# A change to a kernel

A Trainium2 kernel in raw Bass. Each change is traced through the code before it is run; then its result is given, and at the end why.

## The inputs

From the reference program:

~~~python
kernel_name = 'mk_rec_standalone_d1_rec_r8_b88c2e'
~~~

The reference program's inputs, by name, type and shape:

~~~text
r_user: int32 [2048, 1]
r_item: int32 [2048, 3]
r_rec_his: int32 [2048, 200, 3]
L0_rec_table_user: float32 [6250, 64]
L0_rec_table_i1: float32 [1000, 32]
L0_rec_table_i2: float32 [1000, 32]
L0_rec_table_i3: float32 [1000, 32]
L0_rec_w_att1: float32 [36, 384]
L0_rec_b_att1: float32 [36]
L0_rec_w_att2: float32 [1, 36]
L0_rec_b_att2: float32 [1]
L0_rec_w1: float32 [200, 256]
L0_rec_b1: float32 [200]
L0_rec_a1: float32 [200]
L0_rec_g1: float32 [200]
L0_rec_be1: float32 [200]
L0_rec_w2: float32 [80, 200]
L0_rec_b2: float32 [80]
L0_rec_a2: float32 [80]
L0_rec_g2: float32 [80]
L0_rec_be2: float32 [80]
L0_rec_w3: float32 [1, 80]
L0_rec_b3: float32 [1]
~~~

## The kernel

This version passes the check below. Parts that the changes do not touch are left out, as marked.

~~~python
from contextlib import ExitStack
import concourse.bass as bass
from concourse import mybir
F32 = mybir.dt.float32
BF16 = mybir.dt.bfloat16
I32 = mybir.dt.int32
U32 = mybir.dt.uint32
ALU = mybir.AluOpType
ACT = mybir.ActivationFunctionType
AX = mybir.AxisListType
FEAT = (1, 2, 0)
def build(nc, r_user, r_item, r_his, table_user, table_i1, table_i2, table_i3, w_att1, b_att1,
          w_att2, b_att2, w1, b1, a1, g1, be1, w2, b2, a2, g2, be2, w3, b3, out):
    B, HIST, NF = r_his.shape
    V, D = table_i1.shape
    VU, DU = table_user.shape
    HID = w_att1.shape[0]
    H1, H2 = w1.shape[0], w2.shape[0]
    tables = (table_i1, table_i2, table_i3)
    E = NF * D
    EPS = 1e-8
    ROUND = 1.5 * 2.0 ** 23
    POS = HIST // 2
    HI, LO = 40, 25
    MID = LO // 2
    FAR = 2.0 ** 100
    HB = 8
    LP = LO + 1
    HJ, U, W = HB + NF * HI, NF * LP, NF * LO
    TILE, HALF = 128, 64
    TILES = B // TILE
    STEPS = 16
    SLOTS = 32
    PER = 16
    MH = H1 // 2
    ROUNDS = ((0, 4), (4, 8), (8, 12), (12, 16), (16, 19), (19, 22), (22, 25))
    NR = len(ROUNDS)
    assert HI * LO == V and HJ <= 128 and STEPS * 8 == TILE and 2 * POS == HIST
    with ExitStack() as ctx:
        def sb(name, shape, dt=F32):
            return ctx.enter_context(nc.sbuf_tensor(name, shape, dt))
        def pb(name, shape, dt=F32):
            return ctx.enter_context(nc.psum_tensor(name, shape, dt))
        def sem(name):
            return ctx.enter_context(nc.semaphore(name))
        scoretab_flat = sb("scoretab", [128, 2 * NF * HALF * 3 * LO], BF16)
        scoretab = scoretab_flat[:, :].rearrange("p (h j b k v) -> p h j b k v", h=2, j=NF, b=HALF, k=3)
        scores_b = sb("scores_b", [HJ, TILE, 3, LO], BF16)
        wsum_ring = sb("wsum_ring", [128, 2, W, TILE // 4])
        weightsum = sb("weightsum", [128, 4, LO, TILE // 4])
        onehot_hi = sb("onehot_hi", [POS, 4, PER, HJ], BF16)
        onehot_lo = sb("onehot_lo", [POS, 2, PER, NF, LP], BF16)
        scaled_lo = sb("scaled_lo", [POS, 2, PER, 3, U], BF16)
        hiT = sb("hiT", [128, 2, 8 * POS + 128 - POS], BF16)
        score_j = sb("score_j", [POS, 2, PER, NF])
        score_2 = sb("score_2", [POS, PER])
        score = sb("score", [POS, PER])
        score_m = sb("score_m", [POS, PER])
        score_r = sb("score_r", [POS, PER])
        parts = sb("parts", [POS, 2, PER, 3, 2], BF16)
        digits = sb("digits", [POS, 2, 2, 2 * HALF, NF, 2], BF16)
        lo_terms = sb("lo_terms", [POS, 2, NF, 2, 2 * HALF], BF16)
        far_rows = sb("far_rows", [1, 3, LO], BF16)
        far = sb("far", [HB, NF, LO], BF16)
        keep = sb("keep", [POS, 2, 2 * HALF])
# ... lines 66 to 73 left out
        identb = sb("identb", [128, 128], BF16)
# ... lines 75 to 93 left out
        userT = sb("userT", [DU, TILE])
# ... lines 95 to 103 left out
        par1 = sb("par1", [MH, 4, 2])
        par2 = sb("par2", [H2, 4])
        b3s = sb("b3s", [1, 1])
        x1 = sb("x1", [MH, 2, B])
        stats = sb("stats", [128, 3, 4, 6])
        mv = sb("mv", [128, 3, 2])
        dice = sb("dice", [128, 3, 8])
        probs = table_blk[0:1, :, :, :].rearrange("p l j e -> p (l j e)")[:, 0:B]
        tail1 = scoretab_flat[0:MH, :].bitcast(F32)
        gate1 = tail1[:, 0:2 * B].rearrange("p (m b) -> p m b", m=2)
        norm1 = tail1[:, 2 * B:4 * B].rearrange("p (m b) -> p m b", m=2)
        tail2 = wsum_ring[0:H2, :, :, :].rearrange("p a u b -> p (a u b)")
        x2, gate2 = tail2[:, 0:B], tail2[:, B:2 * B]
        norm2 = weightsum[0:H2, :, :, :].rearrange("p a l b -> p (a l b)")[:, 0:B]
        sel = pb("sel", [128, 4, 512])
        hiT_ps = pb("hiT_ps", [128, 1024], BF16)
        wsum_ps = pb("wsum_ps", [128, 512])
        acc = pb("acc", [128, 512])
        misc = pb("misc", [128, 512])
        weights_in = sem("weights_in")
# ... lines 124 to 141 left out
        keep_ready = sem("keep_ready")
        hi_ready = sem("hi_ready")
        lo_ready = sem("lo_ready")
        hiT_full = sem("hiT_full")
        hiT_copied = sem("hiT_copied")
        sel_full = sem("sel_full")
        lo_rows_ready = sem("lo_rows_ready")
        far_made = sem("far_made")
# ... lines 150 to 155 left out
        wsum_full = sem("wsum_full")
        wsum_copied = sem("wsum_copied")
        scoretab_zero = sem("scoretab_zero")
        scoretab_clear = sem("scoretab_clear")
        scoretab_in = [sem(f"scoretab_in{c}") for c in range(8)]
        weightsum_in = sem("weightsum_in")
        split_full = sem("split_full")
        split_copied = sem("split_copied")
        task_full = sem("task_full")
        task_copied = sem("task_copied")
        dve_tail = sem("dve_tail")
        dve_tail_pre = sem("dve_tail_pre")
# ... lines 168 to 176 left out
        out_done = sem("out_done")
        def hi_first(j):
            return HB + j * HI
        prologue = (["attw"] + [("tableT", i) for i in range(7)] + [("digit", 1, 0), ("digit", 0, 0), "item", "query",
                                                                    "w1T", "w1uT", "w2T"])
        DIGITS0 = prologue.index(("digit", 0, 0)) + 1
        ITEM0 = prologue.index("item") + 1
        QUERY0 = prologue.index("query") + 1
        def bank(seq):
            b = sel[:, seq % 4, :] if isinstance(seq, int) and seq < len(prologue) else misc[:, :]
            return b, b.bitcast(BF16)
        def split_bank(first, r):
            banks = [acc[:, :], misc[:, :], wsum_ps[:, :]] + [sel[:, i, :] for i in range(4)]
            n = ROUNDS[r][1] - ROUNDS[r][0]
            return (banks[r] if first else acc[:, :])[:, 0:n * TILE].rearrange("p (b l) -> p b l", l=n)
        FIN = ["finish", "layer1"]
        PARTS = 11
        FIN_SLOT = 7
        EVERY = {0: "item", 1: "query", 2: ("digit", 1, 1), 3: ("digit", 0, 1), FIN_SLOT + PARTS - 1: "finish",
                 FIN_SLOT + PARTS: "layer1", 19: "userT", 20: ("digit", 1, 0), 21: ("digit", 0, 0)}
        IN_FIRST = {s: w for s, w in EVERY.items() if w not in FIN}
        IN_LAST = {s: w for s, w in EVERY.items() if w not in ("item", "query", ("digit", 1, 0), ("digit", 0, 0))}
        def tasks_of(t):
            if isinstance(t, int) and t == 0:
                return IN_FIRST
            return IN_LAST if isinstance(t, int) and t == TILES - 1 else EVERY
        def tasks_start(t):
            if isinstance(t, int) and t == 0:
                return len(prologue)
            return (t - 1) * len(EVERY) + (len(prologue) + len(IN_FIRST))
        def task_before(t, slot):
            return tasks_start(t) + sorted(tasks_of(t)).index(slot)
        LAST_FIN = tasks_start(TILES - 1) + len(IN_LAST)
        CHUNK = TILE // 8
        split_at = {}
        for r, (l0, l1) in enumerate(ROUNDS):
            for piece in ("first", "rest", 1, 2) if l1 - l0 == 4 else ("all", 1, 2):
                split_at[4 + len(split_at)] = (r, piece)
        SPLIT_DONE = 3 * NR
        LAG = 4
        N_SMALL = 2 * NF + 1 + 3 + 8
        EARLY = 3
        RUN = 7
# ... lines 220 to 223 left out
        def _(sp):
            def await_ge(signal, value):
                sp.wait_ge(signal, value)
                if not isinstance(value, int):
                    sp.sem_inc(sp_passed, 1)
# ... lines 229 to 248 left out
            def load_rows(h):
                await_ge(digits_b_ready, 2 * h)
                sp.dma_start(raw[:, :], his_rows[bass.ds(h * 2 * HALF, 2 * HALF), :]).then_inc(raw_in, 16)
            def place_scores(t, c):
                await_ge(split_copied, SPLIT_DONE * (t + 1))
                if isinstance(t, int) and t == 0:
                    sp.wait_ge(scoretab_zero, c // 4 + 1)
                else:
                    await_ge(sel_full, SLOTS * t - (SLOTS - 4 * c - 4))
                hb, rows = c // 4, slice(c % 4 * CHUNK, (c % 4 + 1) * CHUNK)
                for j in range(NF):
                    r = slice(hi_first(j), hi_first(j) + HI)
                    sp.dma_start(scoretab[r, hb, j, rows, :, :].rearrange("p b k v -> p (b k v)"),
                                 scores_b[r, c * CHUNK:(c + 1) * CHUNK, :, :].rearrange("p b k v -> p (b k v)")
                                 ).then_inc(scoretab_in[c], 16)
            def collect_sums(t, w):
                k = 4 * t + w
                await_ge(wsum_copied, 8 * k + 8)
                if not (isinstance(k, int) and k < 1):
                    await_ge(weightsum_in, NF * 16 * k)
                if w == 0 and not (isinstance(t, int) and t == 0):
                    await_ge(task_full, task_before(t, FIN_SLOT + PARTS - 1) + 1)
                for j in range(NF):
                    r = slice(hi_first(j) if j else 0, hi_first(j) + HI)
                    sp.dma_start(weightsum[r, w, :, :].rearrange("p l b -> p (l b)"),
                                 wsum_ring[r, w % 2, j * LO:(j + 1) * LO, :].rearrange("p l b -> p (l b)")
                                 ).then_inc(weightsum_in, 16)
            def tile(t, last=False):
                for c in range(4, 8):
                    place_scores(t, c)
                if not last:
                    load_rows(2 * t + 2)
                if not (isinstance(t, int) and t == 0):
                    collect_sums(t - 1, 3)
                collect_sums(t, 0)
                if not last:
                    load_rows(2 * t + 3)
                collect_sums(t, 1)
                collect_sums(t, 2)
                if not last:
                    for c in range(4):
                        place_scores(t + 1, c)
            load_rows(1)
            for c in range(4):
                place_scores(0, c)
            tile(0)
            with sp.Fori(1, TILES - 1) as t:
                tile(t)
            tile(TILES - 1, last=True)
            collect_sums(TILES - 1, 3)
            sp.wait_ge(head_copied, 8)
            sp.dma_start(out.rearrange("(o b) -> o b", o=1), probs).then_inc(out_done, 16)
            sp.wait_ge(out_done, 16)
# ... lines 302 to 304 left out
            def await_ge(signal, value):
                pool.wait_ge(signal, value)
                if not isinstance(value, int):
                    pool.sem_inc(pool_passed, 1)
# ... lines 309 to 355 left out
            def step(t, n, last=False):
                split(t, n)
                if n == 1 and not last:
                    await_ge(task_full, task_before(t, 0) + 1)
                    copy_item_ids(t + 2, 2 * t + 3)
                    gather_items((0,))
                if n == 2 and not last:
                    gather_items((1, 2))
                if n == 3:
                    if not (isinstance(t, int) and t == 0):
                        await_ge(task_full, tasks_start(t) - 2)
                    gather_users(t, 2 * t + (3 if last else 4))
# ... lines 368 to 405 left out
        def _(pe):
            def await_ge(signal, value):
                pe.wait_ge(signal, value)
                if not isinstance(value, int):
                    pe.sem_inc(pe_passed, 1)
            def hi_columns(s4, g):
                return onehot_hi[:, s4, g, :]
            def transpose_hi(t, s):
                k = t * SLOTS + s
                pe.wait_ge(hi_ready, t * STEPS + s // 2 + 1)
                pe.wait_ge(lo_rows_ready, t * STEPS + s // 2 + 1)
                if not (isinstance(k, int) and k < 1):
                    pe.wait_ge(hiT_copied, k)
                for c in range(8):
                    mm = pe.transpose(hiT_ps[:, c * POS:(c + 1) * POS],
                                      hi_columns((s // 2) % 4, (s % 2) * 8 + c),
                                      identb[0:POS, 0:POS])
                mm.then_inc(hiT_full, 1)
            def read_scores(t, s):
                k = t * SLOTS + s
                pe.wait_ge(hiT_copied, k + 1)
                if s % 4 == 0:
                    pe.wait_ge(scoretab_in[s // 4], (t + 1) * (NF * 16))
                if not (isinstance(k, int) and k < 2):
                    pe.wait_ge(score_ready, k - 1)
                for c in range(8):
                    b = (s % 16) * 4 + c // 2
                    o = sel[:, 2 * (s % 2) + c // 4, (c % 4) * W:(c % 4 + 1) * W].rearrange("p (j v) -> p j v", j=NF)
                    rows = hiT[0:HJ, s % 2, c * POS:c * POS + 128]
                    for i in range(3):
                        mm = pe.matmul(o, rows, scoretab[0:HJ, s // 16, :, b, i, :],
                                       start=(i == 0), stop=(i == 2))
                mm.then_inc(sel_full, 1)
            def add_scores(t, s):
                k = t * SLOTS + s
                n = s // 2
                pe.wait_ge(scaled_ready, t * STEPS + n + 1)
                if not (isinstance(k, int) and k < 1):
                    pe.wait_ge(wsum_copied, k)
                for b in range(4):
                    for i in range(6):
                        g = (s % 2) * 8 + 2 * b + i // 3
                        mm = pe.matmul(wsum_ps[:, b * W:(b + 1) * W].rearrange("p (j v) -> p j v", j=NF), hi_columns(n % 4, g),
                                       scaled_lo[:, n % 2, g, i % 3, :].rearrange("p (j v) -> p j v", j=NF)[:, :, 0:LO],
                                       start=(i == 0), stop=(i == 5))
                mm.then_inc(wsum_full, 1)
# ... lines 452 to 467 left out
            def task(what, seq, t, part=0, parts_n=1):
# ... lines 469 to 519 left out
                    mm = pe.matmul(misc[0:E + 1, 0:TILE], mapq[:, :], item_now[:, :], start=True, stop=True)
                elif name == "finish":
                    if part == 0:
                        await_ge(weightsum_in, (t + 1) * (4 * NF * 16))
                    for lo in share(range(LO)):
                        mm = pe.matmul(misc[0:E, 0:TILE].rearrange("p (w b) -> p w b", w=4),
                                       table_blk[:, lo, :, :].rearrange("p j e -> p (j e)"),
                                       weightsum[0:HJ, :, lo, :], start=(lo == 0), stop=(lo == LO - 1))
                elif name == "userT":
# ... lines 529 to 540 left out
                    mm.then_inc(task_full, 1)
            def slot(t, s, last=False):
                read_scores(t, s)
                if s < SLOTS - 1:
                    transpose_hi(t, s + 1)
                elif not last:
                    transpose_hi(t + 1, 0)
                here = tasks_of(t)
                if FIN_SLOT <= s < FIN_SLOT + PARTS:
                    end = FIN_SLOT + PARTS - 1
# ... lines 551 to 557 left out
                    elif what == "layer1":
                        of = t - 1
                    task(what, task_before(t, s), of)
                if s in split_at and not last:
                    r, piece = split_at[s]
                    if r == 0 and piece == "first":
                        await_ge(task_copied, task_before(t, 1) + 1)
                    split_piece(r, piece, SPLIT_DONE * (t + 1) + (3 * r + (piece if piece in (1, 2) else 0)))
                if s >= LAG:
                    add_scores(t, s - LAG)
                elif not (isinstance(t, int) and t == 0):
                    add_scores(t - 1, s - LAG + SLOTS)
            pe.wait_ge(const_ready, 1)
            for seq, what in enumerate(prologue):
                task(what, seq, 0)
# ... lines 573 to 578 left out
                    if stage == 1 and r == 0:
                        pe.wait_ge(const_ready, 2)
                    split_piece(r, stage if stage else "all", NR * (stage - 1) + r + 1 if stage else 0, first=True)
            transpose_hi(0, 0)
            pe.wait_ge(split_copied, 3 * NR)
            for s in range(SLOTS):
                slot(0, s)
# ... lines 586 to 607 left out
        def _(act):
# ... lines 609 to 626 left out
                act.dma_start(par2[:, i:i + 1], v.rearrange("(p o) -> p o", o=1)).then_inc(small_in, 16)
                n_small += 1
            assert n_small == N_SMALL
            def copy_hiT(t, s):
                k = t * SLOTS + s
                act.wait_ge(hiT_full, k + 1)
                if not (isinstance(k, int) and k < 2):
                    act.wait_ge(sel_full, k - 1)
                act.activation(hiT[:, s % 2, 0:8 * POS], hiT_ps[:, 0:8 * POS], ACT.Copy).then_inc(hiT_copied, 1)
            def copy_sums(t, s):
                act.wait_ge(wsum_full, t * SLOTS + s + 1)
                k = t * 4 + s // 8
                if s % 8 == 0 and not (isinstance(k, int) and k < 2):
                    act.wait_ge(weightsum_in, NF * 16 * (k - 1))
                act.activation(wsum_ring[:, (s // 8) % 2, :, 4 * (s % 8):4 * (s % 8) + 4]
                               .rearrange("p u b -> p b u"),
                               wsum_ps[:, 0:4 * W].rearrange("p (b u) -> p b u", b=4), ACT.Copy
                               ).then_inc(wsum_copied, 1)
            def split_copy(r, stage, full, first=False):
                act.wait_ge(split_full, full)
                act.activation(scores_b[:, :, stage, slice(*ROUNDS[r])], split_bank(first, r), ACT.Copy
                               ).then_inc(split_copied, 1)
            def task(what, seq, t):
# ... lines 650 to 667 left out
                elif name == "digit":
# ... lines 669 to 675 left out
                    ins = act.activation(digits[:, hb, kind, :, :, :].rearrange("p g j d -> p j g d"),
                                         src.rearrange("p (j g) -> p j g", j=NF).unsqueeze(3)
                                         .to_broadcast([POS, NF, 2 * HALF, 2]), ACT.Copy)
                    if kind == 0:
                        for i, f in enumerate((ACT.Copy, ACT.Square)):
                            ins = act.activation(lo_terms[:, hb, :, i, :], src.rearrange("p (j g) -> p j g", j=NF), f)
                elif name == "item":
                    if not (isinstance(t, int) and t <= 1):
                        act.activation(item_prev[:, :], item_last[:, :], ACT.Copy).then_inc(item_kept, 1)
# ... lines 685 to 693 left out
                elif name == "userT":
                    ins = act.activation(userT[:, :], misc[0:DU, 0:TILE], ACT.Copy)
                elif name == "layer1":
                    for m in range(2):
                        ins = act.activation(x1[:, m, bass.ds(t * TILE, TILE)], misc[0:MH, m * TILE:(m + 1) * TILE],
                                             ACT.Identity, bias=par1[:, 0, m:m + 1])
                ins.then_inc(task_copied, 1)
            def lo_rows(t, n):
                k = t * STEPS + n
                hb, g0 = n // 8, (n % 8) * PER
                if n in (0, 8):
                    if isinstance(t, int) and t == 0 and n == 0:
                        act.wait_ge(task_copied, DIGITS0)
                    elif n == 0:
                        act.wait_ge(task_copied, tasks_start(t))
                    else:
                        act.wait_ge(task_copied, task_before(t, 3) + 1)
                if not (isinstance(k, int) and k < 4):
                    act.wait_ge(wsum_full, 2 * k - 6)
                act.activation(onehot_hi[:, n % 4, :, 1:1 + 2 * NF],
                               lo_terms[:, hb, :, :, g0:g0 + PER].rearrange("p j s q -> p q (j s)"), ACT.Copy
                               ).then_inc(lo_rows_ready, 1)
            def slot(t, s, last=False):
                if s < SLOTS - 1:
                    copy_hiT(t, s + 1)
                elif not last:
                    copy_hiT(t + 1, 0)
                if s % 2 == 0 and s < SLOTS - 2:
                    lo_rows(t, s // 2 + 1)
                elif s % 2 == 0 and not last:
                    lo_rows(t + 1, 0)
                here = tasks_of(t)
                if s in here:
                    what = here[s]
# ... lines 728 to 734 left out
                    copy_sums(t, s - LAG)
                elif not (isinstance(t, int) and t == 0):
                    copy_sums(t - 1, s - LAG + SLOTS)
                if s in split_at and split_at[s][1] != "first" and not last:
                    r, piece = split_at[s]
                    stage = piece if piece in (1, 2) else 0
                    if r == 0 and stage == 0:
                        for c in range(8):
                            act.wait_ge(scoretab_in[c], (t + 1) * (NF * 16))
                    split_copy(r, stage, SPLIT_DONE * (t + 1) + (3 * r + stage + 1))
            act.wait_ge(blk_zero, 2)
            for seq, what in enumerate(prologue[:QUERY0]):
                task(what, seq, 0)
            act.wait_ge(small_in, 16 * N_SMALL)
            for seq in range(QUERY0, len(prologue)):
                task(prologue[seq], seq, 0)
            for stage in range(3):
                for r in range(NR):
                    split_copy(r, stage, NR * stage + r + 1, first=True)
            lo_rows(0, 0)
            copy_hiT(0, 0)
            for s in range(SLOTS):
                slot(0, s)
            with act.Fori(1, TILES - 1) as t:
# ... lines 759 to 793 left out
        def _(dve):
            def onehot_high(t, n):
                k = t * STEPS + n
                hb, g0 = n // 8, (n % 8) * PER
                if n == 0:
                    dve.wait_ge(task_copied, DIGITS0 - 1 if isinstance(t, int) and t == 0 else tasks_start(t) - 1)
                elif n == 8:
                    dve.wait_ge(task_copied, task_before(t, 2) + 1)
                if not (isinstance(k, int) and k < 4):
                    dve.wait_ge(wsum_full, 2 * k - 6)
                dve.tensor_tensor(onehot_hi[:, n % 4, :, HB:].rearrange("p g (j v d) -> p g j v d", j=NF, d=2),
                                  digits[:, hb, 1, g0:g0 + PER, :, :].unsqueeze(3)
                                  .to_broadcast([POS, PER, NF, HI // 2, 2]),
                                  iota_hi[:, :].rearrange("p (v d) -> p v d", d=2).unsqueeze(1).unsqueeze(1)
                                  .to_broadcast([POS, PER, NF, HI // 2, 2]),
                                  ALU.is_equal).then_inc(hi_ready, 1)
# ... lines 810 to 824 left out
            def pick(t, s):
                k = t * SLOTS + s
                n = s // 2
                g0 = (s % 2) * 8
                dve.wait_ge(sel_full, k + 1)
                dve.tensor_reduce(score_j[:, n % 2, g0:g0 + 8, :].rearrange("p (q c) j -> p q (c j)", q=2),
                                  sel[0:POS, 2 * (s % 2):2 * (s % 2) + 2, 0:4 * W].rearrange("p q (c v) -> p q c v", v=LO),
                                  AX.X, ALU.max).then_inc(score_ready, 1)
            def scale(t, n):
                k = t * STEPS + n
                dve.wait_ge(lo_ready, k + 1)
                dve.wait_ge(parts_ready, k + 1)
                if not (isinstance(k, int) and k < 2):
                    dve.wait_ge(wsum_full, 2 * k - 2)
                ins = dve.tensor_tensor(
                    scaled_lo[:, n % 2, :, :, :].rearrange("p q i (u d) -> p (q i) u d", d=2),
                    onehot_lo[:, n % 2, :, :, :].rearrange("p q j v -> p q (j v)").unsqueeze(2)
                    .to_broadcast([POS, PER, 3, U]).rearrange("p q i (u d) -> p q i u d", d=2),
                    parts[:, n % 2, :, :, :].rearrange("p q i d -> p (q i) d").unsqueeze(2)
                    .to_broadcast([POS, 3 * PER, U // 2, 2]), ALU.mult)
                ins.then_inc(scaled_ready, 1)
# ... lines 846 to 877 left out
                    dve.tensor_tensor(digits_b[:, 0, :], raw_f[:, :], digit_f, ALU.subtract
                                      ).then_inc(digits_b_ready, 1)
            def step(t, n, last=False):
                if n < STEPS - 1:
                    onehot_high(t, n + 1)
                elif not last:
                    onehot_high(t + 1, 0)
                pick(t, 2 * n)
                onehot_low(t, n)
                pick(t, 2 * n + 1)
                if n == 5:
# ... lines 889 to 891 left out
                if 3 <= n <= 7 and not last:
                    make_digits(2 * t + 2, n - 3, task_before(t, 3) + 1)
                if 11 <= n <= 15 and not last:
                    make_digits(2 * t + 3, n - 11, task_before(t, 21) + 1)
                if n > 0:
                    scale(t, n - 1)
                elif not (isinstance(t, int) and t == 0):
# ... lines 899 to 904 left out
            dve.memset(far[:, :, :], 0.0).then_inc(far_zero, 1)
            dve.wait_ge(far_zero, 1)
            dve.memset(far_rows[:, 2, :], -FAR).then_inc(far_made, 1)
            dve.memset(hiT[:, :, 8 * POS:], 0.0).then_inc(dve_tail_pre, 1)
            dve.memset(onehot_hi[:, :, :, 0:1], 1.0)
            dve.memset(onehot_hi[:, :, :, HB - 1:HB], 0.0).then_inc(dve_tail_pre, 1)
            dve.memset(tableT[E:E + 1, :, :], 0.0).then_inc(dve_tail_pre, 1)
            dve.memset(item_now[E:E + 1, :], 1.0)
            dve.wait_ge(dve_tail_pre, 5)
# ... lines 914 to 931 left out
                                          far[:, j, :].unsqueeze(1).to_broadcast([HB, HALF, LO]))
                ins.then_inc(scoretab_zero, 1)
            dve.wait_ge(const_ready, 3)
            onehot_high(0, 0)
            for op in range(5):
                make_digits(1, op, DIGITS0)
            make_keep(0, 0)
            for n in range(STEPS):
                step(0, n)
            with dve.Fori(1, TILES - 1) as t:
                for n in range(STEPS):
                    step(t, n)
            dve.wait_ge(task_copied, task_before(4 * EARLY, FIN_SLOT + PARTS) + 1)
            for m in range(2):
                for q in range(EARLY):
                    dve.bn_stats(stats[0:MH, m, q, :], x1[:, m, q * 512:(q + 1) * 512])
            for n in range(STEPS):
                step(TILES - 1, n, last=True)
            scale(TILES - 1, STEPS - 1)
            tail_n = [5]
            def chain(ins):
                tail_n[0] += 1
                ins.then_inc(dve_tail_pre, 1)
                dve.wait_ge(dve_tail_pre, tail_n[0])
# ... lines 956 to 992 left out
_INS = ['r_user', 'r_item', 'r_rec_his', 'L0_rec_table_user', 'L0_rec_table_i1', 'L0_rec_table_i2',
# ... lines 994 to 996 left out
def kernel(**inputs):
# ... lines 998 to 1002 left out
    for name in _INS:
        a = np.ascontiguousarray(inputs[name])
        arrays[f"in_{name}_dram"] = a
        args.append(nc.dram_tensor(f"in_{name}_dram", a.shape, mybir.dt.from_np(a.dtype), kind="ExternalInput").ap())
    rows = inputs["r_user"].shape[0]
    out = nc.dram_tensor("out_0_dram", (rows,), F32, kind="ExternalOutput").ap()
# ... lines 1009 to 1012 left out
~~~

## The check

Each version is built for the chip and then run in the instruction-level simulator with its race detector on. The run must end, and the outputs must be finite and agree with the reference within bounds. A version can fail by a data race, a semaphore race, a deadlock, NaN or inf, wrong values, a read of memory that it has not written, or a refusal by the build. The simulator fills memory that was never written with NaN and refuses most reads of bytes that still belong to an earlier tile.

## Change 1, to the kernel above

~~~diff
--- before.py
+++ after.py
@@ -21,6 +21,7 @@
     EPS = 1e-8
     ROUND = 1.5 * 2.0 ** 23
     POS = HIST // 2
+    POSP = 112
     HI, LO = 40, 25
     MID = LO // 2
     FAR = 2.0 ** 100
@@ -32,6 +33,7 @@
     STEPS = 16
     SLOTS = 32
     PER = 16
+    RING = 6
     MH = H1 // 2
     ROUNDS = ((0, 4), (4, 8), (8, 12), (12, 16), (16, 19), (19, 22), (22, 25))
     NR = len(ROUNDS)
@@ -45,13 +47,14 @@
             return ctx.enter_context(nc.semaphore(name))
         scoretab_flat = sb("scoretab", [128, 2 * NF * HALF * 3 * LO], BF16)
         scoretab = scoretab_flat[:, :].rearrange("p (h j b k v) -> p h j b k v", h=2, j=NF, b=HALF, k=3)
-        scores_b = sb("scores_b", [HJ, TILE, 3, LO], BF16)
+        scores_flat = sb("scores_b", [HJ, TILE * 3 * LO], BF16)
+        scores_b = scores_flat[:, :].rearrange("p (b k v) -> p b k v", k=3, v=LO)
         wsum_ring = sb("wsum_ring", [128, 2, W, TILE // 4])
         weightsum = sb("weightsum", [128, 4, LO, TILE // 4])
-        onehot_hi = sb("onehot_hi", [POS, 4, PER, HJ], BF16)
+        onehot_hi = sb("onehot_hi", [POSP, RING, PER, HJ], BF16)
         onehot_lo = sb("onehot_lo", [POS, 2, PER, NF, LP], BF16)
         scaled_lo = sb("scaled_lo", [POS, 2, PER, 3, U], BF16)
-        hiT = sb("hiT", [128, 2, 8 * POS + 128 - POS], BF16)
+        hiT = sb("hiT", [128, 2, PER * POSP + 128 - POSP], BF16)
         score_j = sb("score_j", [POS, 2, PER, NF])
         score_2 = sb("score_2", [POS, PER])
         score = sb("score", [POS, PER])
@@ -59,7 +62,6 @@
         score_r = sb("score_r", [POS, PER])
         parts = sb("parts", [POS, 2, PER, 3, 2], BF16)
         digits = sb("digits", [POS, 2, 2, 2 * HALF, NF, 2], BF16)
-        lo_terms = sb("lo_terms", [POS, 2, NF, 2, 2 * HALF], BF16)
         far_rows = sb("far_rows", [1, 3, LO], BF16)
         far = sb("far", [HB, NF, LO], BF16)
         keep = sb("keep", [POS, 2, 2 * HALF])
@@ -104,11 +106,13 @@
         par1 = sb("par1", [MH, 4, 2])
         par2 = sb("par2", [H2, 4])
         b3s = sb("b3s", [1, 1])
-        x1 = sb("x1", [MH, 2, B])
+        x1_tile = sb("x1_tile", [MH, 2, TILE])
+        x1_rows = nc.dram_tensor("x1_rows", [MH, 2, B], F32).ap()
         stats = sb("stats", [128, 3, 4, 6])
         mv = sb("mv", [128, 3, 2])
         dice = sb("dice", [128, 3, 8])
         probs = table_blk[0:1, :, :, :].rearrange("p l j e -> p (l j e)")[:, 0:B]
+        x1 = scores_flat[0:MH, 0:4 * B].bitcast(F32).rearrange("p (m b) -> p m b", m=2)
         tail1 = scoretab_flat[0:MH, :].bitcast(F32)
         gate1 = tail1[:, 0:2 * B].rearrange("p (m b) -> p m b", m=2)
         norm1 = tail1[:, 2 * B:4 * B].rearrange("p (m b) -> p m b", m=2)
@@ -116,8 +120,7 @@
         x2, gate2 = tail2[:, 0:B], tail2[:, B:2 * B]
         norm2 = weightsum[0:H2, :, :, :].rearrange("p a l b -> p (a l b)")[:, 0:B]
         sel = pb("sel", [128, 4, 512])
-        hiT_ps = pb("hiT_ps", [128, 1024], BF16)
-        wsum_ps = pb("wsum_ps", [128, 512])
+        wsum_ps = pb("wsum_ps", [128, 2, 512])
         acc = pb("acc", [128, 512])
         misc = pb("misc", [128, 512])
         weights_in = sem("weights_in")
@@ -142,8 +145,10 @@
         keep_ready = sem("keep_ready")
         hi_ready = sem("hi_ready")
         lo_ready = sem("lo_ready")
-        hiT_full = sem("hiT_full")
-        hiT_copied = sem("hiT_copied")
+        hiT_in = [sem(f"hiT_in{i}") for i in range(2)]
+        rim_zero = sem("rim_zero")
+        x1_out = sem("x1_out")
+        x1_in = sem("x1_in")
         sel_full = sem("sel_full")
         lo_rows_ready = sem("lo_rows_ready")
         far_made = sem("far_made")
@@ -157,7 +162,7 @@
         wsum_copied = sem("wsum_copied")
         scoretab_zero = sem("scoretab_zero")
         scoretab_clear = sem("scoretab_clear")
-        scoretab_in = [sem(f"scoretab_in{c}") for c in range(8)]
+        scoretab_in = [sem(f"scoretab_in{c}") for c in range(4)]
         weightsum_in = sem("weightsum_in")
         split_full = sem("split_full")
         split_copied = sem("split_copied")
@@ -177,6 +182,12 @@
         out_done = sem("out_done")
         def hi_first(j):
             return HB + j * HI
+        def ring_slot(n):
+            return n % 5 if n < STEPS - 1 else RING - 1
+        def sums_before(k, n):
+            return 2 * k - (8 if 5 <= n < STEPS - 1 else 10 if n < 5 else 2 * STEPS - 2)
+        def ring_used(k, n):
+            return not isinstance(k, int) or sums_before(k, n) > 0
         prologue = (["attw"] + [("tableT", i) for i in range(7)] + [("digit", 1, 0), ("digit", 0, 0), "item", "query",
                                                                     "w1T", "w1uT", "w2T"])
         DIGITS0 = prologue.index(("digit", 0, 0)) + 1
@@ -186,12 +197,12 @@
             b = sel[:, seq % 4, :] if isinstance(seq, int) and seq < len(prologue) else misc[:, :]
             return b, b.bitcast(BF16)
         def split_bank(first, r):
-            banks = [acc[:, :], misc[:, :], wsum_ps[:, :]] + [sel[:, i, :] for i in range(4)]
+            banks = [acc[:, :], misc[:, :], wsum_ps[:, 0, :]] + [sel[:, i, :] for i in range(4)]
             n = ROUNDS[r][1] - ROUNDS[r][0]
             return (banks[r] if first else acc[:, :])[:, 0:n * TILE].rearrange("p (b l) -> p b l", l=n)
         FIN = ["finish", "layer1"]
-        PARTS = 11
-        FIN_SLOT = 7
+        PARTS = 9
+        FIN_SLOT = 8
         EVERY = {0: "item", 1: "query", 2: ("digit", 1, 1), 3: ("digit", 0, 1), FIN_SLOT + PARTS - 1: "finish",
                  FIN_SLOT + PARTS: "layer1", 19: "userT", 20: ("digit", 1, 0), 21: ("digit", 0, 0)}
         IN_FIRST = {s: w for s, w in EVERY.items() if w not in FIN}
@@ -207,13 +218,14 @@
         def task_before(t, slot):
             return tasks_start(t) + sorted(tasks_of(t)).index(slot)
         LAST_FIN = tasks_start(TILES - 1) + len(IN_LAST)
-        CHUNK = TILE // 8
+        CHUNK = TILE // 4
         split_at = {}
         for r, (l0, l1) in enumerate(ROUNDS):
             for piece in ("first", "rest", 1, 2) if l1 - l0 == 4 else ("all", 1, 2):
                 split_at[4 + len(split_at)] = (r, piece)
         SPLIT_DONE = 3 * NR
-        LAG = 4
+        LAG = 5
+        AHEAD = 2
         N_SMALL = 2 * NF + 1 + 3 + 8
         EARLY = 3
         RUN = 7
@@ -249,13 +261,22 @@
             def load_rows(h):
                 await_ge(digits_b_ready, 2 * h)
                 sp.dma_start(raw[:, :], his_rows[bass.ds(h * 2 * HALF, 2 * HALF), :]).then_inc(raw_in, 16)
+            def turn_hi(t, n):
+                k = t * STEPS + n
+                await_ge(hi_ready, k + 1)
+                await_ge(lo_rows_ready, k + 1)
+                if not (isinstance(k, int) and k < 2):
+                    await_ge(sel_full, 2 * k - 2)
+                sp.dma_start(hiT[:, n % 2, 0:PER * POSP].rearrange("p (g l) -> p g l", g=PER),
+                             onehot_hi[:, ring_slot(n), :, :].rearrange("p g h -> p (g h)"), transpose=True
+                             ).then_inc(hiT_in[n % 2], 16)
             def place_scores(t, c):
                 await_ge(split_copied, SPLIT_DONE * (t + 1))
                 if isinstance(t, int) and t == 0:
-                    sp.wait_ge(scoretab_zero, c // 4 + 1)
+                    sp.wait_ge(scoretab_zero, c // 2 + 1)
                 else:
-                    await_ge(sel_full, SLOTS * t - (SLOTS - 4 * c - 4))
-                hb, rows = c // 4, slice(c % 4 * CHUNK, (c % 4 + 1) * CHUNK)
+                    await_ge(sel_full, SLOTS * t - (SLOTS - 8 * c - 8))
+                hb, rows = c // 2, slice(c % 2 * CHUNK, (c % 2 + 1) * CHUNK)
                 for j in range(NF):
                     r = slice(hi_first(j), hi_first(j) + HI)
                     sp.dma_start(scoretab[r, hb, j, rows, :, :].rearrange("p b k v -> p (b k v)"),
@@ -273,23 +294,42 @@
                     sp.dma_start(weightsum[r, w, :, :].rearrange("p l b -> p (l b)"),
                                  wsum_ring[r, w % 2, j * LO:(j + 1) * LO, :].rearrange("p l b -> p (l b)")
                                  ).then_inc(weightsum_in, 16)
+            def keep_x1(t):
+                await_ge(task_copied, task_before(t + 1, FIN_SLOT + PARTS) + 1)
+                sp.dma_start(x1_rows[:, :, bass.ds(t * TILE, TILE)], x1_tile[:, :, :]).then_inc(x1_out, 16)
             def tile(t, last=False):
-                for c in range(4, 8):
-                    place_scores(t, c)
-                if not last:
-                    load_rows(2 * t + 2)
-                if not (isinstance(t, int) and t == 0):
-                    collect_sums(t - 1, 3)
-                collect_sums(t, 0)
-                if not last:
-                    load_rows(2 * t + 3)
-                collect_sums(t, 1)
-                collect_sums(t, 2)
-                if not last:
-                    for c in range(4):
-                        place_scores(t + 1, c)
+                for n in range(STEPS):
+                    if n + AHEAD < STEPS:
+                        turn_hi(t, n + AHEAD)
+                    elif not last:
+                        turn_hi(t + 1, n + AHEAD - STEPS)
+                    if n == 0:
+                        place_scores(t, 3)
+                    if n in (1, 9) and not last:
+                        load_rows(2 * t + 2 + n // 9)
+                    if n == 2 and not (isinstance(t, int) and t == 0):
+                        collect_sums(t - 1, 3)
+                    if n == 8:
+                        collect_sums(t, 0)
+                    if n == 10:
+                        collect_sums(t, 1)
+                    if n == 11 and not last and not (isinstance(t, int) and t == 0):
+                        keep_x1(t - 1)
+                    if n == 11 and last:
+                        sp.wait_ge(x1_out, 16 * (TILES - 2))
+                        sp.wait_ge(scoretab_in[3], TILES * NF * 16)
+                        sp.dma_start(x1[:, :, 0:(TILES - 2) * TILE], x1_rows[:, :, 0:(TILES - 2) * TILE]).then_inc(x1_in, 16)
+                    if n == 14 and not last:
+                        place_scores(t + 1, 0)
+                    if n == 14:
+                        collect_sums(t, 2)
+                    if n == 15 and not last:
+                        place_scores(t + 1, 1)
+                        place_scores(t + 1, 2)
             load_rows(1)
-            for c in range(4):
+            for n in range(AHEAD):
+                turn_hi(0, n)
+            for c in range(3):
                 place_scores(0, c)
             tile(0)
             with sp.Fori(1, TILES - 1) as t:
@@ -409,29 +449,20 @@
                 if not isinstance(value, int):
                     pe.sem_inc(pe_passed, 1)
             def hi_columns(s4, g):
-                return onehot_hi[:, s4, g, :]
-            def transpose_hi(t, s):
-                k = t * SLOTS + s
-                pe.wait_ge(hi_ready, t * STEPS + s // 2 + 1)
-                pe.wait_ge(lo_rows_ready, t * STEPS + s // 2 + 1)
-                if not (isinstance(k, int) and k < 1):
-                    pe.wait_ge(hiT_copied, k)
-                for c in range(8):
-                    mm = pe.transpose(hiT_ps[:, c * POS:(c + 1) * POS],
-                                      hi_columns((s // 2) % 4, (s % 2) * 8 + c),
-                                      identb[0:POS, 0:POS])
-                mm.then_inc(hiT_full, 1)
+                return onehot_hi[0:POS, s4, g, :]
             def read_scores(t, s):
                 k = t * SLOTS + s
-                pe.wait_ge(hiT_copied, k + 1)
-                if s % 4 == 0:
-                    pe.wait_ge(scoretab_in[s // 4], (t + 1) * (NF * 16))
+                if s % 2 == 0:
+                    pe.wait_ge(hiT_in[s // 2 % 2], 16 * (t * (STEPS // 2) + s // 4 + 1))
+                if s % 8 == 0:
+                    pe.wait_ge(scoretab_in[s // 8], (t + 1) * (NF * 16))
                 if not (isinstance(k, int) and k < 2):
                     pe.wait_ge(score_ready, k - 1)
                 for c in range(8):
                     b = (s % 16) * 4 + c // 2
                     o = sel[:, 2 * (s % 2) + c // 4, (c % 4) * W:(c % 4 + 1) * W].rearrange("p (j v) -> p j v", j=NF)
-                    rows = hiT[0:HJ, s % 2, c * POS:c * POS + 128]
+                    g = (s % 2) * 8 + c
+                    rows = hiT[0:HJ, s // 2 % 2, g * POSP:g * POSP + 128]
                     for i in range(3):
                         mm = pe.matmul(o, rows, scoretab[0:HJ, s // 16, :, b, i, :],
                                        start=(i == 0), stop=(i == 2))
@@ -440,12 +471,13 @@
                 k = t * SLOTS + s
                 n = s // 2
                 pe.wait_ge(scaled_ready, t * STEPS + n + 1)
-                if not (isinstance(k, int) and k < 1):
-                    pe.wait_ge(wsum_copied, k)
+                if not (isinstance(k, int) and k < 2):
+                    pe.wait_ge(wsum_copied, k - 1)
                 for b in range(4):
                     for i in range(6):
                         g = (s % 2) * 8 + 2 * b + i // 3
-                        mm = pe.matmul(wsum_ps[:, b * W:(b + 1) * W].rearrange("p (j v) -> p j v", j=NF), hi_columns(n % 4, g),
+                        mm = pe.matmul(wsum_ps[:, s % 2, b * W:(b + 1) * W].rearrange("p (j v) -> p j v", j=NF),
+                                       hi_columns(ring_slot(n), g),
                                        scaled_lo[:, n % 2, g, i % 3, :].rearrange("p (j v) -> p j v", j=NF)[:, :, 0:LO],
                                        start=(i == 0), stop=(i == 5))
                 mm.then_inc(wsum_full, 1)
@@ -541,10 +573,6 @@
                     mm.then_inc(task_full, 1)
             def slot(t, s, last=False):
                 read_scores(t, s)
-                if s < SLOTS - 1:
-                    transpose_hi(t, s + 1)
-                elif not last:
-                    transpose_hi(t + 1, 0)
                 here = tasks_of(t)
                 if FIN_SLOT <= s < FIN_SLOT + PARTS:
                     end = FIN_SLOT + PARTS - 1
@@ -558,15 +586,15 @@
                     elif what == "layer1":
                         of = t - 1
                     task(what, task_before(t, s), of)
+                if s >= LAG:
+                    add_scores(t, s - LAG)
+                elif not (isinstance(t, int) and t == 0):
+                    add_scores(t - 1, s - LAG + SLOTS)
                 if s in split_at and not last:
                     r, piece = split_at[s]
                     if r == 0 and piece == "first":
                         await_ge(task_copied, task_before(t, 1) + 1)
                     split_piece(r, piece, SPLIT_DONE * (t + 1) + (3 * r + (piece if piece in (1, 2) else 0)))
-                if s >= LAG:
-                    add_scores(t, s - LAG)
-                elif not (isinstance(t, int) and t == 0):
-                    add_scores(t - 1, s - LAG + SLOTS)
             pe.wait_ge(const_ready, 1)
             for seq, what in enumerate(prologue):
                 task(what, seq, 0)
@@ -579,7 +607,6 @@
                     if stage == 1 and r == 0:
                         pe.wait_ge(const_ready, 2)
                     split_piece(r, stage if stage else "all", NR * (stage - 1) + r + 1 if stage else 0, first=True)
-            transpose_hi(0, 0)
             pe.wait_ge(split_copied, 3 * NR)
             for s in range(SLOTS):
                 slot(0, s)
@@ -627,12 +654,6 @@
                 act.dma_start(par2[:, i:i + 1], v.rearrange("(p o) -> p o", o=1)).then_inc(small_in, 16)
                 n_small += 1
             assert n_small == N_SMALL
-            def copy_hiT(t, s):
-                k = t * SLOTS + s
-                act.wait_ge(hiT_full, k + 1)
-                if not (isinstance(k, int) and k < 2):
-                    act.wait_ge(sel_full, k - 1)
-                act.activation(hiT[:, s % 2, 0:8 * POS], hiT_ps[:, 0:8 * POS], ACT.Copy).then_inc(hiT_copied, 1)
             def copy_sums(t, s):
                 act.wait_ge(wsum_full, t * SLOTS + s + 1)
                 k = t * 4 + s // 8
@@ -640,7 +661,7 @@
                     act.wait_ge(weightsum_in, NF * 16 * (k - 1))
                 act.activation(wsum_ring[:, (s // 8) % 2, :, 4 * (s % 8):4 * (s % 8) + 4]
                                .rearrange("p u b -> p b u"),
-                               wsum_ps[:, 0:4 * W].rearrange("p (b u) -> p b u", b=4), ACT.Copy
+                               wsum_ps[:, s % 2, 0:4 * W].rearrange("p (b u) -> p b u", b=4), ACT.Copy
                                ).then_inc(wsum_copied, 1)
             def split_copy(r, stage, full, first=False):
                 act.wait_ge(split_full, full)
@@ -676,9 +697,6 @@
                     ins = act.activation(digits[:, hb, kind, :, :, :].rearrange("p g j d -> p j g d"),
                                          src.rearrange("p (j g) -> p j g", j=NF).unsqueeze(3)
                                          .to_broadcast([POS, NF, 2 * HALF, 2]), ACT.Copy)
-                    if kind == 0:
-                        for i, f in enumerate((ACT.Copy, ACT.Square)):
-                            ins = act.activation(lo_terms[:, hb, :, i, :], src.rearrange("p (j g) -> p j g", j=NF), f)
                 elif name == "item":
                     if not (isinstance(t, int) and t <= 1):
                         act.activation(item_prev[:, :], item_last[:, :], ACT.Copy).then_inc(item_kept, 1)
@@ -694,9 +712,12 @@
                 elif name == "userT":
                     ins = act.activation(userT[:, :], misc[0:DU, 0:TILE], ACT.Copy)
                 elif name == "layer1":
+                    direct = isinstance(t, int) and t >= TILES - 2
+                    if direct:
+                        act.wait_ge(scoretab_in[3], TILES * NF * 16)
                     for m in range(2):
-                        ins = act.activation(x1[:, m, bass.ds(t * TILE, TILE)], misc[0:MH, m * TILE:(m + 1) * TILE],
-                                             ACT.Identity, bias=par1[:, 0, m:m + 1])
+                        o = x1[:, m, t * TILE:(t + 1) * TILE] if direct else x1_tile[:, m, :]
+                        ins = act.activation(o, misc[0:MH, m * TILE:(m + 1) * TILE], ACT.Identity, bias=par1[:, 0, m:m + 1])
                 ins.then_inc(task_copied, 1)
             def lo_rows(t, n):
                 k = t * STEPS + n
@@ -708,20 +729,13 @@
                         act.wait_ge(task_copied, tasks_start(t))
                     else:
                         act.wait_ge(task_copied, task_before(t, 3) + 1)
-                if not (isinstance(k, int) and k < 4):
-                    act.wait_ge(wsum_full, 2 * k - 6)
-                act.activation(onehot_hi[:, n % 4, :, 1:1 + 2 * NF],
-                               lo_terms[:, hb, :, :, g0:g0 + PER].rearrange("p j s q -> p q (j s)"), ACT.Copy
-                               ).then_inc(lo_rows_ready, 1)
+                if ring_used(k, n):
+                    act.wait_ge(wsum_full, sums_before(k, n))
+                low = digits[:, hb, 0, g0:g0 + PER, :, 0]
+                rows = onehot_hi[0:POS, ring_slot(n), :, 1:1 + 2 * NF].rearrange("p g (j i) -> p g j i", i=2)
+                act.activation(rows[:, :, :, 0], low, ACT.Copy)
+                act.activation(rows[:, :, :, 1], low, ACT.Square).then_inc(lo_rows_ready, 1)
             def slot(t, s, last=False):
-                if s < SLOTS - 1:
-                    copy_hiT(t, s + 1)
-                elif not last:
-                    copy_hiT(t + 1, 0)
-                if s % 2 == 0 and s < SLOTS - 2:
-                    lo_rows(t, s // 2 + 1)
-                elif s % 2 == 0 and not last:
-                    lo_rows(t + 1, 0)
                 here = tasks_of(t)
                 if s in here:
                     what = here[s]
@@ -735,11 +749,18 @@
                     copy_sums(t, s - LAG)
                 elif not (isinstance(t, int) and t == 0):
                     copy_sums(t - 1, s - LAG + SLOTS)
+                ahead = s // 2 + AHEAD
+                if s % 2 == 0 and ahead < STEPS:
+                    lo_rows(t, ahead)
+                elif s % 2 == 0 and not last:
+                    lo_rows(t + 1, ahead - STEPS)
+                if s == SLOTS - 2 and not last and not (isinstance(t, int) and t == 0):
+                    act.wait_ge(x1_out, 16 * t)
                 if s in split_at and split_at[s][1] != "first" and not last:
                     r, piece = split_at[s]
                     stage = piece if piece in (1, 2) else 0
                     if r == 0 and stage == 0:
-                        for c in range(8):
+                        for c in range(4):
                             act.wait_ge(scoretab_in[c], (t + 1) * (NF * 16))
                     split_copy(r, stage, SPLIT_DONE * (t + 1) + (3 * r + stage + 1))
             act.wait_ge(blk_zero, 2)
@@ -748,11 +769,11 @@
             act.wait_ge(small_in, 16 * N_SMALL)
             for seq in range(QUERY0, len(prologue)):
                 task(prologue[seq], seq, 0)
+            for n in range(AHEAD):
+                lo_rows(0, n)
             for stage in range(3):
                 for r in range(NR):
                     split_copy(r, stage, NR * stage + r + 1, first=True)
-            lo_rows(0, 0)
-            copy_hiT(0, 0)
             for s in range(SLOTS):
                 slot(0, s)
             with act.Fori(1, TILES - 1) as t:
@@ -799,9 +820,9 @@
                     dve.wait_ge(task_copied, DIGITS0 - 1 if isinstance(t, int) and t == 0 else tasks_start(t) - 1)
                 elif n == 8:
                     dve.wait_ge(task_copied, task_before(t, 2) + 1)
-                if not (isinstance(k, int) and k < 4):
-                    dve.wait_ge(wsum_full, 2 * k - 6)
-                dve.tensor_tensor(onehot_hi[:, n % 4, :, HB:].rearrange("p g (j v d) -> p g j v d", j=NF, d=2),
+                if ring_used(k, n):
+                    dve.wait_ge(wsum_full, sums_before(k, n))
+                dve.tensor_tensor(onehot_hi[0:POS, ring_slot(n), :, HB:].rearrange("p g (j v d) -> p g j v d", j=NF, d=2),
                                   digits[:, hb, 1, g0:g0 + PER, :, :].unsqueeze(3)
                                   .to_broadcast([POS, PER, NF, HI // 2, 2]),
                                   iota_hi[:, :].rearrange("p (v d) -> p v d", d=2).unsqueeze(1).unsqueeze(1)
@@ -878,11 +899,11 @@
                     dve.tensor_tensor(digits_b[:, 0, :], raw_f[:, :], digit_f, ALU.subtract
                                       ).then_inc(digits_b_ready, 1)
             def step(t, n, last=False):
-                if n < STEPS - 1:
-                    onehot_high(t, n + 1)
+                pick(t, 2 * n)
+                if n + AHEAD < STEPS:
+                    onehot_high(t, n + AHEAD)
                 elif not last:
-                    onehot_high(t + 1, 0)
-                pick(t, 2 * n)
+                    onehot_high(t + 1, n + AHEAD - STEPS)
                 onehot_low(t, n)
                 pick(t, 2 * n + 1)
                 if n == 5:
@@ -905,9 +926,11 @@
             dve.memset(far[:, :, :], 0.0).then_inc(far_zero, 1)
             dve.wait_ge(far_zero, 1)
             dve.memset(far_rows[:, 2, :], -FAR).then_inc(far_made, 1)
-            dve.memset(hiT[:, :, 8 * POS:], 0.0).then_inc(dve_tail_pre, 1)
-            dve.memset(onehot_hi[:, :, :, 0:1], 1.0)
-            dve.memset(onehot_hi[:, :, :, HB - 1:HB], 0.0).then_inc(dve_tail_pre, 1)
+            dve.memset(onehot_hi[96:POSP, :, :, :], 0.0).then_inc(rim_zero, 1)
+            dve.memset(hiT[:, :, PER * POSP:], 0.0).then_inc(dve_tail_pre, 1)
+            dve.wait_ge(rim_zero, 1)
+            dve.memset(onehot_hi[0:POS, :, :, 0:1], 1.0)
+            dve.memset(onehot_hi[0:POS, :, :, HB - 1:HB], 0.0).then_inc(dve_tail_pre, 1)
             dve.memset(tableT[E:E + 1, :, :], 0.0).then_inc(dve_tail_pre, 1)
             dve.memset(item_now[E:E + 1, :], 1.0)
             dve.wait_ge(dve_tail_pre, 5)
@@ -932,7 +955,8 @@
                                           far[:, j, :].unsqueeze(1).to_broadcast([HB, HALF, LO]))
                 ins.then_inc(scoretab_zero, 1)
             dve.wait_ge(const_ready, 3)
-            onehot_high(0, 0)
+            for n in range(AHEAD):
+                onehot_high(0, n)
             for op in range(5):
                 make_digits(1, op, DIGITS0)
             make_keep(0, 0)
@@ -941,13 +965,13 @@
             with dve.Fori(1, TILES - 1) as t:
                 for n in range(STEPS):
                     step(t, n)
-            dve.wait_ge(task_copied, task_before(4 * EARLY, FIN_SLOT + PARTS) + 1)
+            for n in range(STEPS):
+                step(TILES - 1, n, last=True)
+            scale(TILES - 1, STEPS - 1)
+            dve.wait_ge(x1_in, 16)
             for m in range(2):
                 for q in range(EARLY):
                     dve.bn_stats(stats[0:MH, m, q, :], x1[:, m, q * 512:(q + 1) * 512])
-            for n in range(STEPS):
-                step(TILES - 1, n, last=True)
-            scale(TILES - 1, STEPS - 1)
             tail_n = [5]
             def chain(ins):
                 tail_n[0] += 1
~~~

### Trace

1. The diff in order.
- Constants: `POSP = 112`, `RING = 6`; `PARTS`/`FIN_SLOT` become 9/8, `CHUNK` 32, `LAG` 5, `AHEAD` 2.
- Buffers: `scores_b` becomes a view of `scores_flat`; `onehot_hi` is [112, 6, 16, HJ]; `hiT` is [128, 2, 16·112+16]; `lo_terms` and `hiT_ps` go; `wsum_ps` gets two banks; `x1` becomes an alias of `scores_flat`, with `x1_tile` and DRAM `x1_rows`.
- Semaphores: `hiT_in[2]`, `rim_zero`, `x1_out`, `x1_in` are new; `hiT_full` and `hiT_copied` go; `scoretab_in` has 4.
- SP: `turn_hi` (DMA transpose), `keep_x1`, reordered `tile`.
- PE: `transpose_hi` removed; `read_scores` and `add_scores` re-indexed; `add_scores` before `split_piece`.
- ACT: `copy_hiT` removed; `lo_rows` from `digits`; `layer1` to two targets; `x1_out` wait.
- DVE: `onehot_high` two steps ahead, rim memset, `bn_stats` moved.

2. Shapes. HJ = 8 + 3·40 = 128 needs NF = 3. `POS <= 112` with the rim memset starting at 96 suggests POS between 97 and 112, likely 100 (HIST 200). U = 78, W = 75. PSUM: `sel` 4 banks, `wsum_ps` 2, `acc` 1, `misc` 1, total 8. Four windows of 75 fill 300 of 512 columns in each bank. PSUM fits.

3. SBUF growth per partition. `onehot_hi` goes from 4·16·128·2 = 16384 to 24576, +8192. `hiT` goes from 2·828·2 = 3312 to 2·1808·2 = 7232, +3920. `lo_terms` frees 2·3·2·128·2 = 3072. `x1` frees 2·B·4; with B = 2048 (4 tiles per 512 columns, `4 * EARLY`, `stats` with 4 groups) that is 16384, and `x1_tile` adds 1024. Net is about −6300, so space shrinks. `scores_flat` holds 9600 elements against 4B = 8192, so the alias fits.

4. Is the transpose legal? Source `onehot_hi[:, slot, :, :]` is [112, 2048] bf16; 112 is a multiple of 16 and the dtype is 2 bytes. Destination [128, 16, 112] at ring offset n%2·3616 bytes, and 3616 = 113·32, aligned within the tensor. Source slot stride 4096 is aligned. SP is HWDGE and the destination is SBUF. A transpose of [112, 2048] yields 2048 rows of 112, folded as 16 groups of 128 partitions. For destination `[p, g, l]` the source column is g·128+p, which is what `read_scores` wants. Whether the builder accepts a 3-D destination against a 2-D source is not printed; the Trainium skill does not say, though a blocked output is the natural form for a wide input. Only SP's queue transposes among the printed DMAs, so the two-stream corruption in the Trainium skill's DMA page is absent.

5. Who writes partitions 100 to 111 before the transpose reads them? `memset(onehot_hi[96:POSP...], 0.0)` bumps `rim_zero`. Then `wait_ge(rim_zero, 1)` precedes the column memsets on 0:POS, closing the 96..99 overlap. `turn_hi(0,0)` waits `hi_ready` 1, issued by DVE after `dve_tail_pre` 5. That count comprises hiT tail, onehot column, tableT, and two unseen increments; the number of increments in this block is unchanged. The rim memset completed before `rim_zero`. Columns: 0, 1..6, 7, 8..127 cover HJ with HB = 8. Column 7 and column 0 come from the memsets; the first of these has no increment, but a later same-engine instruction has. All six slots are covered.

6. Do the 128-wide windows read written bytes? `g*POSP + 128` for g = 15 ends at 1808, the tensor end; the last 16 columns are zeroed. For g < 15 the window reaches into the next group, written by the same DMA.

7. Ring reuse. `ring_slot`: n 0–4, 5–9, 10–14 map to 0–4, n = 15 maps to 5. For 5 ≤ n < 15 the previous user is step k−5, whose sums finish at 2(k−5)+2 = 2k−8. For n < 5 the previous user is n+10 of the prior tile, k−6, giving 2k−10. For n = 15, k−16 gives 2k−30 = 2k−(2·16−2). All match. Is the transpose of the old slot also finished? `wsum_full` at step k−5 implies `scaled_ready`, which follows picks of that step, which follow `sel_full`, which followed the `hiT_in` wait. Ordered.

8. Does the ring wait deadlock? DVE at step (t, n) issues `onehot_high` k+2, needing `wsum_full` 2(k+2)−8 = 2k−4, after `pick(2k)`. PE with LAG 5 emits sums j in slot j+5: sums 2k−5 (count 2k−4) lie in slot 2k, after `read_scores(2k)`. Those need `scaled_ready` for step k−3; `scale(k−1)` runs at the end of step k, so scale k−3 is done in step k−2. For n < 5 the need is 2k−6, looser; n = 15 is far looser. The same wait on ACT sits in slot s = 2n after `copy_sums(s−5)`. Fine. PE slot s needs `scaled_ready` for floor((s−5)/2): at s = 2n, step n−3; at s = 2n+1, n−2, done in DVE step n−1.

9. `hiT` reuse. `turn_hi(k)` waits `sel_full` 2k−2, meaning slots up to 2k−3, step k−2, finished. Two in-flight DMAs use distinct semaphores. `hiT_in[n%2]` at step k: 16·(8t + n//2 + 1). With s//4 = n//2, it matches. Can a later increment satisfy it early? The next on the same semaphore waits `sel_full`, after PE's wait. Clean.

10. `score_ready`: `read_scores` k needs k−1, meaning pick k−2 done. `wsum_ps` halves: `add_scores` k waits `wsum_copied` k−1, so copy k−2 of the same bank is complete. The ACT read uses `s % 2`. First-use copies of the prologue use `wsum_ps[:,0]`, guarded by `split_copied` 21.

11. SP order for deadlock. At tile iteration n, SP issues `turn_hi(n+2)`, needing `sel_full` 2(n+2)−2 = 2n+2, slots through 2n+1. At n = 0: `place_scores(t,3)` needs previous tile `sel_full` 32t, fine, and `split_copied`. PE needs chunk 3 at slot 24. In the first tile, `place_scores(0,c)` for c < 3 precedes. At n = 2, `collect_sums(t−1,3)` needs 32t `wsum_copied`; those are emitted by ACT slot 4. `turn_hi(4)` needs only slot 5. After it, PE needs step 3's transpose at slot 6, issued already. Fine. At n = 8, `collect_sums(t,0)` needs 8 copies plus `task_full` of finish at slot 16; the preceding `turn_hi(10)` waited slots through 17. Transposes 9 and 10 are out, so PE may reach slot 21. ACT copy of sums 16 (k = 2) needs `weightsum_in` for w = 0, at slot 21, fine. At n = 10, w = 1 needs 16 copies, slot 20. At n = 14, w = 2 needs 24 copies, slot 28, while transposes through 16 are issued. Copy 24 at slot 29 needs w = 1. Fine.

12. Finish in PE starts in slot 8 and needs all of tile t−1's `weightsum_in`; collection of w = 3 at SP n = 2 waits copy 31 at slot 4. `turn_hi(4)` waits slot 5. Closes. PE at slot 8 blocks nothing SP needs first.

13. `place_scores(t+1,0)` at n = 14 needs `split_copied` 21(t+2): `split_at` has 4 rounds of 4 plus 3 of 3 = 25 pieces, slots 4..28. ACT's last is slot 28, and transposes through step 16 are issued already. It also needs `sel_full` 32(t+1)−24. Chunks 1 and 2 at n = 15: 32(t+1)−16 = slot 15 and 32(t+1)−8 = slot 23. Fine. Does `split_copy` at slot 5 wait `scoretab_in[3]` of tile t? Issued at n = 0 with only prior-tile waits. PE's r = 0 piece reads only PSUM; fine.

14. `x1_tile`: layer1 at slot 17 of tile t writes t−1. `keep_x1(t−1)` at n = 11 waits `task_before(t,17)+1`. Next overwrite is in tile t+1, after ACT waits `x1_out` 16·t at slot 30 of tile t. Stores made by then: tiles 1..t, that is t. Exact. Total after TILES−2 is 14, matching the last tile's wait, 16·14. ACT in the last tile: layer1 of TILES−2 is written direct, and `x1_in` loads 0..TILES−3. Disjoint columns.

15. Alias `x1` over `scores_flat`: last readers are the chunk DMAs for the last tile. The ACT direct write waits `scoretab_in[3]` alone; the SP load likewise. Do chunks 0–2 of the last tile have to be done? Chunk 3's DMA waits nothing about 1 and 2. In the Trainium skill's DMA page, completion is not FIFO per issuing engine. For ACT at slot 17: `misc` was filled by PE in slot 17, after PE waited chunks 0, 1 and 2 at slots 0, 8 and 16; ACT's `task_full` orders it. For SP at n = 11: `turn_hi(13)` waited `sel_full` through slot 23, so chunks 0–2 had landed before PE's increment. Chunk 3 is explicit. Closed. The split copies' writes precede those DMAs.

16. DVE reads `x1` after `x1_in` 16: columns 0:1536 = 12 tiles, within 14 loaded. The fourth group's reads lie in left-out lines; the old code needed a `task_copied` wait at LAST_FIN + len(FIN). `task_before(4*EARLY, …)` is gone without a dangling use.

17. `lo_rows` now reads `digits[:, hb, 0]` on ACT, written by ACT itself. The `task_copied` waits: n = 0 uses `tasks_start(t)`, n = 8 uses `task_before(t,3)+1`. Issue is at slot 2(n−2): n = 8 at slot 12, n = 0 at slot 28 of t−1, after slot 21. `digits` overwritten at hb = 0 slot 21: readers of n ≤ 7 were issued by slot 10. hb = 1 is overwritten at slot 3; reader n = 15 was issued at slot 26. `onehot_low` on DVE is left out and previously read `digits` too; step 7 finishes by slot 15. For hb = 1, slots 2 and 3 of tile t+1 rewrite while DVE's `onehot_high(15)` and `onehot_low(15)` ran in tile t. Any wait there is in left-out task lines. `make_digits` waits `task_before` counts, unchanged.

18. Final weighing. No printed race or cycle remains. Riskiest is the `x1` alias on `scores_flat`, closed by `sp.wait_ge(scoretab_in[3], TILES * NF * 16)` with `sel_full` in `turn_hi`; the blocked transpose destination is the residual build risk. The forecast is a pass.

Verdict before the run: it passes the check (chance of passing: 70 in 100).

### Result

The version passed the check. It also gave the right result on a Trainium2 chip.

## Why change 1 passed

A near version failed with a semaphore race:

~~~text
SemaphoreRace: PE (I-1940) waits for semaphore $122 hiT_in >= 16, which can be met by SP (I-79) (incremented it to 16) and also by SP (I-82) (incremented it to 32): on hardware the wait may pass after either.
~~~

From that version to this one (the hunks that bear on the fault; 13 others are left out):

~~~diff
--- before.py
+++ after.py
@@ -143,6 +146,8 @@
         hi_ready = sem("hi_ready")
         lo_ready = sem("lo_ready")
-        hiT_in = sem("hiT_in")
+        hiT_in = [sem(f"hiT_in{i}") for i in range(2)]
         rim_zero = sem("rim_zero")
+        x1_out = sem("x1_out")
+        x1_in = sem("x1_in")
         sel_full = sem("sel_full")
         lo_rows_ready = sem("lo_rows_ready")
@@ -265,5 +270,5 @@
                 sp.dma_start(hiT[:, n % 2, 0:PER * POSP].rearrange("p (g l) -> p g l", g=PER),
                              onehot_hi[:, ring_slot(n), :, :].rearrange("p g h -> p (g h)"), transpose=True
-                             ).then_inc(hiT_in, 16)
+                             ).then_inc(hiT_in[n % 2], 16)
             def place_scores(t, c):
                 await_ge(split_copied, SPLIT_DONE * (t + 1))
@@ -437,5 +454,5 @@
                 k = t * SLOTS + s
                 if s % 2 == 0:
-                    pe.wait_ge(hiT_in, 16 * (t * STEPS + s // 2 + 1))
+                    pe.wait_ge(hiT_in[s // 2 % 2], 16 * (t * (STEPS // 2) + s // 4 + 1))
                 if s % 8 == 0:
                     pe.wait_ge(scoretab_in[s // 8], (t + 1) * (NF * 16))
~~~

The easiest place to break is the completion signal of the transposes. `for n in range(AHEAD): turn_hi(0, n)` puts steps 0 and 1 in flight together, and neither waits on `sel_full`.

The near version counted both on one `hiT_in`. Its message says the PE wait for 16 can be met by SP I-79 or by SP I-82; likely these are `turn_hi(0, 0)` and `turn_hi(0, 1)`. The Trainium skill's DMA page gives the mechanism: engines finish independently, so increments of a later DMA in flight can fill the count before the earlier data has landed. It asks for one semaphore per in-flight slot.

Here `.then_inc(hiT_in[n % 2], 16)` separates neighbours. The next user of the same semaphore is step k+2, held by `await_ge(sel_full, 2 * k - 2)`, which for it means 2k+2 score reads. Those are slots 0 to 2k+1, so PE has already passed its `hiT_in` wait for step k. PE's target `16 * (t * (STEPS // 2) + s // 4 + 1)` gives 16 for step 0, 32 for step 2 and 16 on the other semaphore for step 1, each with one possible source. The same `sel_full` wait protects the `hiT` half from being overwritten while it is read. The pass in the simulator and the separate correct chip run agree with this.

The trace in hindsight. The forecast was right, and step 9 decided it with the correct numbers. Step 13 is false where it says chunk 3 is "Issued at n = 0 with only prior-tile waits": SP first runs `turn_hi(t, 2)`, which for t above 0 waits for `sel_full` 32t+2, two reads of the current tile. No cycle follows: both reads belong to step 0, so of tile t's DMAs they need only the transpose of step 0 and chunk 0. Step 13 is also false where it says "PE's r = 0 piece reads only PSUM": the Trainium skill's PSUM page says that TensorE cannot read PSUM.

Step 16's "LAST_FIN" wait and step 17's claim that `onehot_low` read `digits` rest on left-out lines. Steps 2 and 3 infer POS and B. The result settles step 4's doubt about the blocked transpose destination: it builds and gives right values.

To carry over. When a change puts two DMAs in flight at once, check that they count on different semaphores unless every wait on a shared one counts both, and that the next DMA on each semaphore is ordered after the consumer's wait for the previous one or after the increments which that wait counts.
